# A change to a kernel

A Trainium2 kernel in raw Bass. Each change is traced through the code before it is run; then its result is given, and at the end why.

## The inputs

From the reference program:

~~~python
kernel_name = 'mk_flamingo_gated_d1_seqx_r4_4389c5'
~~~

The reference program's inputs, by name, type and shape:

~~~text
x: float32 [8, 256, 256]
ctx_1024: float32 [8, 256, 256]
mask_BxS2_bf1: bool [8, 256]
mask_BxSxS2_bf1: bool [8, 256, 256]
g_xattn: float32 [1]
g_ffn: float32 [1]
L0_xattn_Wq: float32 [256, 256]
L0_xattn_Wk: float32 [256, 256]
L0_xattn_Wv: float32 [256, 256]
L0_xattn_Wo: float32 [256, 256]
L0_xattn_bo: float32 [256]
L0_ffn_clip_x: float32 [1]
L0_ffn_clip_down: float32 [1]
L0_ffn_w_gate: float32 [704, 256]
L0_ffn_w_up: float32 [704, 256]
L0_ffn_w_down: float32 [256, 704]
~~~

## The kernel

This version passes the check below. Parts that the changes do not touch are left out, as marked.

~~~python
from contextlib import ExitStack
import concourse.bass as bass
from concourse import mybir
P = 128
ALU = mybir.AluOpType
ACT = mybir.ActivationFunctionType
AX = mybir.AxisListType
F32 = mybir.dt.float32
BF16 = mybir.dt.bfloat16
U8 = mybir.dt.uint8
MAGIC = 12582912.0
QMAX = 127.0
MASKED = 1e30
EPS = 1e-5
class Chain:
    def __init__(self, engine, sem):
        self.engine, self.sem, self.base, self.n = engine, sem, 0, 0
    def then(self, instruction):
        instruction.then_inc(self.sem, 1)
        self.n += 1
        return self.base + self.n
    def wait(self):
        self.engine.wait_ge(self.sem, self.base + self.n)
    def step(self, instruction):
        self.then(instruction)
        self.wait()
    def loop(self, i, per_iteration):
        self.before = self.base + self.n
        self.per = per_iteration
        self.base, self.n = self.before + i * per_iteration, 0
    def end(self, iterations):
        assert self.n == self.per, (self.n, self.per)
        self.base, self.n = self.before + iterations * self.per, 0
def flamingo_block(nc, x, ctx_in, mask_rows, mask_full, g_xattn, g_ffn, Wq, Wk, Wv, Wo, bo,
                   clip_x, clip_down, w_gate, w_up, w_down, out):
    B, S, E = x.shape
    I = w_gate.shape[0]
    H = 16
    D = E // H
    EC = E // P
    QC = S // P
    NT = B * QC
    T = B * S
    IC = -(-I // P)
    ILAST = I - (IC - 1) * P
    GROUPS = H // 4
# ... lines 47 to 49 left out
    KM = KR + 2
    HH = H // 2
    NCH = 4
    CW = T // NCH
    CT = CW // P
    PE_AT = {("pv", 3): H + 1, "max_tr": 1, ("back", 3): H + 3, ("pv", 0): 5, "att_tr": H + 5, "out": H + 7,
# ... lines 56 to 62 stand in the diff
    assert E == 2 * P and S == 2 * P and D == 16 and CW == 512
    scratch = nc.dram_tensor("qk_parts", (B, 2, 3, E, S), BF16).ap()
    x_dram = x.rearrange("b (c p) e -> p (b c) e", p=P)
    ctx_dram = ctx_in.rearrange("b (c p) e -> p (b c) e", p=P)
    out_dram = out.rearrange("b (c p) e -> p (b c) e", p=P)
    with ExitStack() as stack:
        def sb(name, shape, dt=F32):
            return stack.enter_context(nc.sbuf_tensor(name, shape, dt))
        def pb(name, shape, dt=F32):
            return stack.enter_context(nc.psum_tensor(name, shape, dt))
        def sem(name):
            return stack.enter_context(nc.semaphore(name))
        x_rows = sb("x_rows", [P, NT, E])
        w_t = sb("w_t", [P, 4, EC, E])
        v_all = sb("v_all", [P, NT, E])
        v_cur = sb("v_cur", [P, 2, QC, H, 2 * D])
        mask_u8 = sb("mask_u8", [P, NT, S], U8)
        mask_bias = sb("mask_bias", [P, NT, S], BF16)
        wgu_rows = sb("wgu_rows", [P, 2, IC, E])
        wd_rows = sb("wd_rows", [P, EC, I])
        wgu_b = sb("wgu_b", [P, 2, IC, E], BF16)
        wd_b = sb("wd_b", [P, EC, I], BF16)
        wgu_t = sb("wgu_t", [P, 2, EC, IC * P], BF16)
        wd_t = sb("wd_t", [P, IC, E], BF16)
# ... lines 87 to 89 left out
        tg_bo = sb("tg_bo", [P, E])
        wd_scale = sb("wd_scale", [P, E])
        wd_diag = sb("wd_diag", [P, EC, P])
        neg_max = sb("neg_max", [P, 2, QC, H])
        max_f = sb("max_f", [HH, 2, S])
        max_parts = sb("max_parts", [HH, 2, 2, S], BF16)
        rec = sb("rec", [P, 2, QC, 4])
        stats1 = sb("stats1", [P, 2, QC, 6])
        mv1 = sb("mv1", [P, 2, QC, 2])
        rs1 = sb("rs1", [P, 2, QC])
        newton = sb("newton", [P, 3, QC])
# ... lines 101 to 107 stand in the diff
        mask_sum = sb("mask_sum", [P, NT])
        mask_all = sb("mask_all", [P, 1])
        full_rows = sb("full_rows", [P, 1], mybir.dt.int32)
        pad_u8 = sb("pad_u8", [NT, P], U8)
        pad_f = sb("pad_f", [NT, P])
        magic = sb("magic", [P, 1])
        minus_masked = sb("minus_masked", [P, 1])
        poison = sb("poison", [P, NT])
        gate_x = sb("gate_x", [P, NT])
        w_amax = sb("w_amax", [P, 2 * IC + EC])
        w_scale = sb("w_scale", [P, 2 * IC + EC])
# ... lines 119 to 125 stand in the diff
        k_st = big[:, words:2 * words].bitcast(BF16).rearrange("p (a h s) -> p a h s", a=2, h=H)
        ctx_rows = big[:, 2 * words:2 * words + 2 * QC * E].rearrange("p (a c e) -> p a c e", a=2, c=QC)
        p_buf = big[:, 2 * words:2 * words + HH * QC * S].rearrange("p (h c s) -> p h c s", h=HH, c=QC)
        h_all = big[:, :].rearrange("p (c t) -> p c t", c=IC)
        arena = sb("arena", [P, 8192])
        used = [0]
        def part(size, first=False):
            used[0] = size if first else used[0] + size
            assert used[0] <= 8192
            return arena[:, used[0] - size:used[0]]
        w_rows = part(4 * EC * E, True).rearrange("p (w c e) -> p w c e", w=4, c=EC)
        xn = part(2 * QC * E).rearrange("p (a c e) -> p a c e", a=2, c=QC)
        xn_t = part(2 * EC * S).rearrange("p (a n) -> p a n", a=2)
        ctx_t = part(2 * EC * S).rearrange("p (a n) -> p a n", a=2)
        parts = part(2 * 2 * 3 * EC * S // 2).bitcast(BF16).rearrange("p (a w k n) -> p a w k n", a=2, w=2, k=3)
        resid = sb("resid", [P, 2, 2, EC * S])
# ... lines 142 to 148 stand in the diff
        silu = part(3 * CW).rearrange("p (a t) -> p a t", a=3)
        up_scaled = part(CW)
        h_round = wgu_rows[:].rearrange("p g c e -> p (g c e)").rearrange(
            "p (a c t) -> p a c t", a=CT, c=IC)
        hq = part(IC * T // 2, True).bitcast(BF16).rearrange("p (c t) -> p c t", c=IC)
# ... lines 154 to 182 left out
        a_done, max_done = sem("a_done"), sem("max_done")
        mt_done, mf_done, mp_done = sem("mt_done"), sem("mf_done"), sem("mp_done")
        s_done, exp_done = sem("s_done"), sem("exp_done")
        v_ready = sem("v_ready")
        pv_done, ot_done = sem("pv_done"), sem("ot_done")
# ... lines 188 to 198 stand in the diff
        pad_zero, h_scale_ready = sem("pad_zero"), sem("h_scale_ready")
        y_rounded, y_free, hq_ready = sem("y_rounded"), sem("y_free"), sem("hq_ready")
        down_done, y_scaled, out_ready = sem("down_done"), sem("y_scaled"), sem("out_ready")
        out_last = sem("out_last")
        dve_chain, pool_chain = sem("dve_chain"), sem("pool_chain")
        G, CLIP, TG, EXPC, SIG = (scal[:, n:n + 2] for n in (0, 2, 4, 6, 8))
        AMAX, S_X, INV_X, HMAX, S_H, INV_H, OUT_S, PSUM_, PALL, TMP, TMP2 = (scal[:, n:n + 1] for n in range(10, 21))
        block = stack.enter_context(nc.Block())
        def tiles(b):
            return slice(QC * b, QC * b + QC) if isinstance(b, int) else bass.ds(b * QC, QC)
        def tile(t):
            return slice(t, t + 1) if isinstance(t, int) else bass.ds(t, 1)
        def at_head(places, h, b, p, first=False, ahead=True):
            return [(what, b - 1, 1 - p) if at >= H else (what, b, p) for what, at in places.items()
                    if at == h + H and not first or at == h and (ahead or "next" not in what)]
        def leftover(places):
            return [what for what, at in sorted(places.items(), key=lambda x: x[1]) if at >= H]
        def w_load(queue, n, w):
            queue.dma_start(w_rows[:, n], w.rearrange("(c p) e -> p c e", p=P)).then_inc(w_in[n], 16)
        def ctx_load(queue, b):
            if b >= 2:
                queue.wait_ge(ct_done, b - 1)
            queue.dma_start(ctx_rows[:, b % 2], ctx_dram[:, tiles(b)]).then_inc(c_in[b % 2], 16)
        def product_free(n, c):
# ... lines 223 to 228 stand in the diff
            with engine.Fori(0, (last - first + 1) // 2) as i:
                step(i * 2 + first, first % 2, i)
                step(i * 2 + (first + 1), 1 - first % 2, i)
        @block.sync
        def _(sp):
            def x_load(b):
                if b >= 2:
                    sp.wait_ge(x_in[b % 2], 16 * (b // 2))
                sp.dma_start(x_rows[:, tiles(b)], x_dram[:, tiles(b)]).then_inc(x_in[b % 2], 16)
# ... lines 238 to 257 left out
            for b in range(5, B):
                x_load(b)
            w_load(sp, 3, Wo)
            def stack_load(b, p, half):
                h = slice(HH * half, HH * half + HH)
                parts_of = [scratch[tile(b), w].rearrange("a k (d h) s -> (a k d) h s", h=H) for w in range(2)]
# ... lines 264 to 273 left out
            for b in range(B):
# ... lines 275 to 281 left out
                if b + 4 < B:
                    ctx_load(sp, b + 4)
                if 1 <= b <= 4:
                    first, half = divmod(b - 1, 2)
                    sp.wait_ge(parts_out[first], 32)
                    stack_load(first, first, half)
            for p in range(2):
                sp.wait_ge(parts_out[p], 16 + 16 * B // 2)
            def step(b, p, i=None, ahead=True, after=True):
                max_rows(b, p, 1)
                if after:
                    sp.wait_ge(s_done, H * b + HH)
                    stack_load(b + 2, p, 0)
                if ahead:
                    max_rows(b + 1, 1 - p, 0)
                if after:
                    sp.wait_ge(s_done, H * b + H)
                    stack_load(b + 2, p, 1)
# ... lines 300 to 303 left out
            step(7, 1, ahead=False, after=False)
            with sp.Fori(0, B - 1) as b:
                sp.wait_ge(out_ready, b + 1)
                sp.dma_start(out_dram[:, tiles(b)], x_rows[:, tiles(b)]).then_inc(stored, 16)
            sp.wait_ge(out_last, 1)
            sp.dma_start(out_dram[:, tiles(B - 1)], x_rows[:, tiles(B - 1)]).then_inc(stored, 16)
            sp.wait_ge(stored, 16 * B)
        @block.gpsimd
        def _(pool):
# ... lines 313 to 320 left out
            pool.sem_inc(rs2_ready, 1)
            pool.memset(wd_t[ILAST:P, IC - 1], 0.0).then_inc(pad_zero, 1)
            pool.wait_ge(pad_zero, 1)
            def rstd(y, var, v, t, out):
                alone(pool)
                chain.step(pool.tensor_scalar(v, var, EPS, None, ALU.add))
                chain.step(pool.tensor_tensor(y, v, minus_half[:], ALU.pow))
                chain.step(pool.tensor_tensor(t, v, y, ALU.mult))
                chain.step(pool.tensor_tensor(v, t, y, ALU.mult))
                alone(pool)
                chain.step(pool.tensor_scalar(t, v, -0.5, 1.5, ALU.mult, ALU.add))
                alone(pool)
                return pool.tensor_tensor(out, y, t, ALU.mult)
# ... lines 334 to 336 left out
            def lo_parts(b, p):
                for w in range(2):
                    pool.wait_ge(mid_done, 2 * b + w + 1)
                    pool.tensor_tensor(parts[:, p, w, LO[w]], resid[:, p, w], parts[:, p, w, MID[w]],
                                       ALU.subtract).then_inc(lo_done, 1)
# ... lines 342 to 350 left out
            with pool.Fori(0, 2) as i:
                chain.loop(i, 10)
                project(i * 2, 0)
                project(i * 2 + 1, 1)
            chain.end(2)
            def v_copy(b, p):
                alone(pool)
                pool.tensor_copy(v_cur[:, p, :, :, 0:D],
                                 v_all[:, tiles(b)].rearrange("p c (h d) -> p c h d", h=H)).then_inc(v_ready, 1)
            def max_split(b, half):
                pool.wait_ge(mf_done, 2 * b + half + 1)
                alone(pool)
# ... lines 363 to 379 stand in the diff
                pool.tensor_tensor(x_rows[:, tiles(b)], x_rows[:, tiles(b)],
                                   tg_bo[:].unsqueeze(1).to_broadcast([P, QC, E]), ALU.add
                                   ).then_inc(x_res_ready, 1)
                if ahead:
# ... lines 384 to 393 stand in the diff
            lo_parts(6, 0)
            lo_parts(7, 1)
            pool.wait_ge(v_stored, B + 1)
# ... lines 397 to 433 stand in the diff
                                   ).then_inc(out_ready, 1)
        @block.scalar
        def _(act):
            ctx_load(act, 0)
            w_load(act, 1, Wk)
# ... lines 439 to 441 left out
            def weight_copy(n):
                act.wait_ge(w_tr, n + 1)
                src = spare[n % 2][:].rearrange("p (c f) -> p c f", c=EC)
                if n < 2:
                    for c in range(EC):
                        done = act.activation(w_t[:, n, c].rearrange("p (d h) -> p d h", d=D),
                                              src[:, c].rearrange("p (h d) -> p d h", d=D), ACT.Copy)
                else:
                    done = act.activation(w_t[:, n], src, ACT.Copy)
                done.then_inc(w_ready, 1)
            def xt_copy(b, p):
                act.wait_ge(xt_done, b + 1)
                act.activation(xn_t[:, p], bank_b[:, p], ACT.Copy).then_inc(xn_t_ready, 1)
            def project(b, p, j, ahead=True, pieces=(0, 0, 0)):
                for w, done in enumerate((q_done, k_done)):
# ... lines 457 to 459 left out
                    act.activation(parts[:, p, w, HI[w]], bank_a[:, w], ACT.Copy).then_inc(hi_done, 1)
                    if w == 0:
                        round_weights(pieces[0], pieces[1])
                for w in range(2):
                    act.wait_ge(res_done, 2 * b + w + 3)
                    act.activation(parts[:, p, w, MID[w]], resid[:, p, w], ACT.Copy).then_inc(mid_done, 1)
                    if w == 0:
                        act.wait_ge(v_done, b + 1)
                        act.activation(v_all[:, tiles(b)], bank_o[:].rearrange("p (c e) -> p c e", c=QC), ACT.Copy
                                       ).then_inc(v_stored, 1)
                if ahead:
# ... lines 471 to 478 left out
            def max_copy(b, half, start=False):
# ... lines 480 to 482 left out
                act.activation(max_f[:, half], bank_m[0:HH, 0:S], ACT.Copy).then_inc(mf_done, 1)
# ... lines 484 to 486 left out
            def round_weights(first, last):
                if last > first:
                    act.wait_ge(w_scaled, 1)
                for rows, n, r in weight_pieces[first:last]:
                    act.activation(rows, rows, ACT.Identity, scale=w_inv[0:r, n:n + 1], bias=magic[0:r]
                                   ).then_inc(w_rounded, 1)
            def mask_biases(b):
                act.wait_ge(mask_in, 16)
                t = bass.ds(b * (2 * QC), 2 * QC)
                act.activation(mask_bias[:, t], mask_u8[:, t], ACT.Identity, scale=MASKED, bias=minus_masked[:]
# ... lines 497 to 503 left out
            act.activation(EXPC, CLIP, ACT.Exp, scale=-1.0).then_inc(tanhs, 1)
# ... lines 505 to 509 left out
            project(6, 0, 3, ahead=False, pieces=(5, 8, 10))
            project(7, 1, 3, ahead=False, pieces=(10, 12, 14))
            def exp(b, h, start):
                act.wait_ge(s_done, H * b + h + 1)
                if not (start and h < HH):
                    act.wait_ge(pv_done, GROUPS * b + h // 4 - 1)
                act.activation(p_buf[:, h % HH], bank_a[:, h % 2].rearrange("p (c s) -> p c s", c=QC), ACT.Exp,
                               scale=SCALE).then_inc(exp_done, 1)
            def ot_copy(b, g, start=False):
# ... lines 519 to 521 left out
                act.activation(o_t[:, g % 2], bank_o[:, 0:S], ACT.Copy).then_inc(ot_done, 1)
            def att_copy(b):
                act.wait_ge(at_tr, b + 1)
                act.activation(att_t[:], bank_m[:].rearrange("p (c s) -> p c s", c=EC), ACT.Copy
                               ).then_inc(at_done, 1)
            def ffn_weights(n):
                act.wait_ge(wq_tr, n + 1)
                bank = bank_b[:, n % 2].bitcast(BF16)
                if n < 6:
                    g, c = n // 3, 2 * (n % 3)
                    w = min(2 * P, I - c * P)
                    act.activation(wgu_t[:, g, :, c * P:c * P + w],
                                   bank[:, 0:2 * EC * P].rearrange("p (k f) -> p k f", k=EC)[:, :, 0:w],
                                   ACT.Copy).then_inc(wq_ready, 1)
                elif n < 9:
                    c = 2 * (n - 6)
                    w = 2 if n < 8 else 1
                    act.activation(wd_t[:, c:c + w], bank[:, 0:w * E].rearrange("p (c e) -> p c e", c=w),
                                   ACT.Copy).then_inc(wq_ready, 1)
                else:
                    act.activation(wd_t[0:ILAST, IC - 1], bank[0:ILAST, 0:E], ACT.Copy).then_inc(wq_ready, 1)
            def other(what, b, start=False):
                if what == "max":
                    max_copy(b, 1, start)
                elif what == "next_max":
                    max_copy(b + 1, 0)
                elif what == "att":
# ... lines 549 to 551 left out
            def step(b, p, i=None, first=False, ahead=True):
                for h in range(H):
                    exp(b, h, first)
                    for what, of, _ in at_head(ACT_AT, h, b, p, first, ahead):
                        other(what, of, first)
                    if not ahead and h >= HH:
                        ffn_weights(h - HH)
            step(0, 0, first=True)
            pairs(act, 1, 6, step)
            step(7, 1, ahead=False)
            for what in leftover(ACT_AT):
                other(what, 7)
                if what == ("ot", 3):
# ... lines 565 to 570 stand in the diff
                act.activation(xq_t[:, :, bass.ds(n * CW, CW)],
                               bank_m[:].bitcast(BF16).rearrange("p (k t) -> p k t", k=EC), ACT.Copy
                               ).then_inc(xq_t_ready, 1)
            def silus(n, copy=True):
                for c in range(IC):
                    u = n * IC + c
                    r = P if c < IC - 1 else ILAST
                    act.wait_ge(gate_done, u + 1)
                    act.wait_ge(*product_free(n, c))
                    act.activation(silu[0:r, c % 3], bank_b[0:r, c % 3], ACT.Silu,
                                   scale=w_scale_x[0:r, c:c + 1]).then_inc(silu_done, 1)
                    if c in POOL_CHUNKS:
                        act.wait_ge(up_done, u + 1)
                        act.activation(up_scaled[:], bank_a[:, 0], ACT.Copy, scale=w_scale_x[:, IC + c:IC + c + 1]
# ... lines 585 to 594 stand in the diff
            silus(3, copy=False)
            act.wait_ge(h_scale_ready, 1)
            with act.Fori(0, NCH) as n:
                for q in range(CT):
                    t = n * CT + q
                    act.wait_ge(y_free, t + 1)
                    act.activation(h_round[:, q], h_all[:, :, bass.ds(t * P, P)], ACT.Identity,
                                   scale=INV_H, bias=magic[:]).then_inc(y_rounded, 1)
        @block.vector
        def _(dve):
# ... lines 605 to 607 left out
            dve.memset(magic[:], MAGIC).then_inc(consts, 1)
            dve.memset(ones_f[:], 1.0).then_inc(consts, 1)
            for s, n in ((res_done, 2), (v_stored, 1), (h_done, 2), (pool_h_done, 1), (y_free, CT), (y_scaled, 4)):
                dve.sem_inc(s, n)
            def stats(b, p, j):
                dve.wait_ge(x_in[p], j * 16 + 16)
                alone(dve)
                for c in range(QC):
                    chain.then(dve.bn_stats(stats1[:, p, c], x_rows[:, tile(b * QC + c)]))
                chain.wait()
                alone(dve)
# ... lines 619 to 621 left out
            def normalise(b, p):
                dve.wait_ge(rstd_done, b + 1)
                for c in range(QC):
                    done = dve.tensor_scalar(xn[:, p, c], x_rows[:, tile(b * QC + c)].squeeze(1),
                                             mv1[:, p, c, 0:1], rs1[:, p, c:c + 1], ALU.subtract, ALU.mult)
# ... lines 627 to 630 left out
            def maxima(b, p, h, bank):
                dve.wait_ge(a_done, H * b + h + 1)
                dve.tensor_reduce(neg_max[:, p, :, h], bank.rearrange("p (c s) -> p c s", c=QC),
                                  axis=AX.X, op=ALU.max, negate=True).then_inc(max_done, 1)
            def project(b, p, j, xs=True, st=True, heads=None):
# ... lines 636 to 639 left out
                for w in range(2):
                    dve.wait_ge(hi_done, 2 * b + w + 1)
                    dve.tensor_tensor(resid[:, p, w], bank_a[:, w], parts[:, p, w, HI[w]], ALU.subtract
# ... lines 643 to 651 left out
            def mask_sums(n):
                dve.wait_ge(mask_in, 16)
                t = bass.ds(n * (NT // 4), NT // 4)
                chain.then(dve.tensor_reduce(mask_sum[:, t], mask_u8[:, t], axis=AX.X, op=ALU.add))
            def weight_amax(g):
                dve.wait_ge(ffn_w_in, 80)
                chain.then(dve.tensor_reduce(w_amax[:, bass.ds(g * IC, IC - 1)], wgu_rows[:, tile(g), 0:IC - 1].squeeze(1),
                                             axis=AX.X, op=ALU.max, apply_absolute_value=True))
                chain.then(dve.tensor_reduce(w_amax[0:ILAST, bass.ds(g * IC + (IC - 1), 1)],
                                             wgu_rows[0:ILAST, tile(g), IC - 1].squeeze(1),
                                             axis=AX.X, op=ALU.max, apply_absolute_value=True))
            chain.step(dve.memset(w_amax[:], 1.0))
            chain.then(dve.memset(h_max[:], 0.0))
# ... lines 665 to 671 left out
            with dve.Fori(0, 2) as i:
                chain.loop(i, 8)
# ... lines 674 to 678 left out
            chain.end(2)
            dve.wait_ge(pad_in, 16)
            dve.tensor_copy(pad_f[:], pad_u8[:]).then_inc(pad_ready, 1)
            chain.wait()
            dve.tensor_reduce(mask_all[:], mask_sum[:], axis=AX.X, op=ALU.min).then_inc(all_ready, 1)
            project(4, 0, 2, heads=range(0, 4))
            chain.step(dve.tensor_reduce(w_amax[:, 2 * IC:], wd_rows[:], axis=AX.X, op=ALU.max, apply_absolute_value=True))
            chain.step(dve.tensor_scalar(w_scale[:], w_amax[:], 1.0 / QMAX, None, ALU.mult))
            dve.reciprocal(w_inv[:], w_scale[:]).then_inc(w_scaled, 1)
            project(5, 1, 2, st=False, heads=range(4, 8))
            dve.wait_ge(tanhs, 2)
            dve.tensor_scalar(tg_bo[:], tg_bo[:], TG[:, 0:1], None, ALU.mult).then_inc(tg_ready, 1)
            chain.step(dve.tensor_scalar(EXPC, EXPC, 1.0, None, ALU.add))
            chain.then(dve.reciprocal(SIG, EXPC))
            dve.wait_ge(full_counted, 1)
            chain.step(dve.tensor_tensor(poison[:], mask_sum[:], bank_o[:, 0:NT], ALU.min))
            chain.step(dve.reciprocal(poison[:], poison[:]))
            chain.step(dve.tensor_scalar(poison[:], poison[:], 0.0, None, ALU.mult))
            dve.tensor_reduce(PSUM_, poison[:], axis=AX.X, op=ALU.add).then_inc(poison_sum, 1)
            dve.tensor_scalar(gate_x[:], poison[:], TG[:, 0:1], None, ALU.add).then_inc(gate_ready, 1)
            dve.tensor_copy(full_rows[:], bank_o[:, NT:NT + 1]).then_inc(full_ready, 1)
# ... lines 700 to 702 left out
            def reciprocals(b, g):
                dve.wait_ge(ot_tr, GROUPS * b + g + 1)
                chain.then(dve.reciprocal(rec[:, g % 2], rows[:, :, :, D]))
            def divide(b, p, g):
                chain.wait()
                dve.tensor_tensor(att[:, p, :, 4 * D * g:4 * D * (g + 1)].rearrange("p c (h d) -> p c h d", h=4),
                                  rows[:, :, :, 0:D],
                                  rec[:, g % 2].unsqueeze(3).to_broadcast([P, QC, 4, D]), ALU.mult
                                  ).then_inc(nrm_done, 1)
            def residual(b):
                dve.wait_ge(x_res_ready, b + 1)
                dve.wait_ge(wo_done, b + 1)
                for c in range(QC):
                    t = tile(b * QC + c)
                    done = dve.scalar_tensor_tensor(x_rows[:, t].squeeze(1), bank_m[:, c * E:(c + 1) * E],
                                                    gate_x[:, t], x_rows[:, t].squeeze(1), ALU.mult, ALU.add)
                done.then_inc(x2_done, 1)
            def row_stats(b, c):
                dve.wait_ge(x2_done, b + 1)
                alone(dve)
# ... lines 723 to 742 stand in the diff
                          (wgu_b[0:ILAST, :, IC - 1], wgu_rows[0:ILAST, :, IC - 1]), (wd_b[:], wd_rows[:]))
                if u == 0:
                    dve.wait_ge(w_rounded, 2 * IC + EC)
                    for whole, rounded in ranges:
                        chain.then(dve.tensor_scalar(whole, rounded, -MAGIC, None, ALU.add))
                if u == 2:
                    chain.wait()
                    for whole, _ in ranges:
                        done = dve.tensor_scalar(whole, whole, QMAX, -QMAX - 1, ALU.min, ALU.max)
                    done.then_inc(w_whole, 1)
                if u == 3:
                    for c in range(EC):
                        done = dve.tensor_scalar(wd_diag[:, c], ident_f[:], w_scale[:, 2 * IC + c:2 * IC + c + 1],
                                                 None, ALU.mult)
                    done.then_inc(diag_ready, 1)
            def other(what, b, p):
                if what == "residual":
# ... lines 760 to 821 stand in the diff
            clip()
            up_banks = (bank_b[:, 3], bank_a[:, 0], bank_a[:, 1])
            dve.wait_ge(pad_zero, 2)
            def h_maximum(n, c):
                r, u = (P if c < IC - 1 else ILAST), n * IC + c
# ... lines 827 to 830 left out
                chain.then(dve.tensor_reduce(h_max[0:r, tile(u)], h_all[0:r, c, bass.ds(n * CW, CW)], axis=AX.X, op=ALU.max,
                                             apply_absolute_value=True))
            def products(n, ahead=False):
                for c, maxima_of in zip(DVE_CHUNKS, ((), (0,), (2, 1), (3,))):
# ... lines 835 to 837 left out
                    dve.scalar_tensor_tensor(h_all[0:r, c, bass.ds(n * CW, CW)], up_banks[c % 3][0:r],
                                             w_scale_x[0:r, IC + c:IC + c + 1], silu[0:r, c % 3],
                                             ALU.mult, ALU.mult).then_inc(h_done, 1)
                    for m in maxima_of:
                        h_maximum(n, m)
                    if ahead and c == 3:
                        quantise(n + 2, n)
                    if ahead and c == IC - 1:
# ... lines 846 to 848 left out
            with dve.Fori(0, 2) as n:
                chain.loop(n, IC + 1)
                products(n, ahead=True)
            chain.end(2)
            products(2)
            products(3)
            chain.wait()
            dve.tensor_reduce(TMP2, h_max[:], axis=AX.X, op=ALU.max).then_inc(amax_part, 1)
            dve.wait_ge(amax_spread, 2)
            chain.step(dve.tensor_reduce(HMAX, bank_m[:, 0:P], axis=AX.X, op=ALU.max))
            chain.step(dve.tensor_scalar(S_H, HMAX, SIG[:, 1:2], 1.0 / QMAX, ALU.mult, ALU.mult))
            dve.reciprocal(INV_H, S_H).then_inc(h_scale_ready, 1)
            chain.step(dve.tensor_scalar(OUT_S, S_H, TG[:, 1:2], None, ALU.mult))
            chain.then(dve.tensor_scalar(wd_scale[:], wd_scale[:], OUT_S, None, ALU.mult))
            def whole(b):
                def round_tile(i):
                    dve.wait_ge(y_rounded, i + 1)
                    dve.tensor_scalar(hq[:, :, i * P:(i + 1) * P], h_round[:, i % CT], -MAGIC, None, ALU.add
                                      ).then_inc(y_free, 1)
                def clip_tile(i):
                    t = slice(i * P, (i + 1) * P)
                    dve.wait_ge(y_free, i + CT + 1)
                    dve.tensor_scalar(hq[:, :, t], hq[:, :, t], QMAX, -QMAX - 1, ALU.min, ALU.max
# ... lines 872 to 880 left out
            def scale_down(b):
                if b == 0:
                    chain.wait()
                dve.wait_ge(down_done, b + 1)
                dve.tensor_tensor(v_all[:, tiles(b)], bank_b[:, b % 4].rearrange("p (c e) -> p c e", c=QC),
                                  wd_scale[:].unsqueeze(1).to_broadcast([P, QC, E]), ALU.mult
                                  ).then_inc(y_scaled, 1)
            for b in range(B):
# ... lines 889 to 891 left out
            scale_down(B - 2)
            scale_down(B - 1)
            dve.wait_ge(y_scaled, B + 4)
            dve.tensor_tensor(x_rows[:, tiles(B - 1)], x_rows[:, tiles(B - 1)], v_all[:, tiles(B - 1)], ALU.add
                              ).then_inc(out_last, 1)
        @block.tensor
        def _(pe):
            mm, tr = nc.tensor.matmul, nc.tensor.transpose
            pe.wait_ge(idents, 4)
            def weight_tr(n):
                pe.wait_ge(w_in[n], 16)
                for k in range(EC):
                    for f in range(EC):
                        done = tr(spare[n % 2][:, k * E + f * P:k * E + (f + 1) * P],
# ... lines 906 to 920 left out
            def max_tr(b, p, half, used):
                pe.wait_ge(*used)
                pe.wait_ge(max_done, H * b + HH * (half + 1))
# ... lines 924 to 928 left out
            def early_scores(h):
# ... lines 930 to 935 left out
                else:
                    pe.wait_ge(w_ready, 4)
                    pe.wait_ge(mask_ready, B // 2)
# ... lines 939 to 943 left out
            def project(b, p, j, ahead=True, heads=None):
                for w, (src, ready, done) in enumerate(((xn_t, xn_t_ready, q_done), (ctx_t, ctx_t_ready, k_done))):
                    pe.wait_ge(ready, b + 1)
                    pe.wait_ge(res_done, 2 * b + w + 1)
                    for f in range(EC):
                        for k in range(EC):
                            last = mm(bank_a[:, w, f * S:(f + 1) * S], w_t[:, w, k, f * P:(f + 1) * P],
                                      src[:, p, k * S:(k + 1) * S], start=(k == 0), stop=(k == EC - 1))
                    last.then_inc(done, 1)
# ... lines 953 to 958 left out
                for c in range(QC):
                    for k in range(EC):
                        last = mm(bank_o[:, c * E:(c + 1) * E], ctx_t[:, p, k * S + c * P:k * S + (c + 1) * P],
                                  w_t[:, 2, k], start=(k == 0), stop=(k == EC - 1))
                last.then_inc(v_done, 1)
                if heads:
                    early_scores(heads[2])
                if ahead:
# ... lines 967 to 976 left out
            with pe.Fori(0, 2) as i:
# ... lines 978 to 985 left out
            tr(bank_o[:, 0:NT], pad_f[:], ident_f[0:NT, 0:NT])
            mm(bank_o[:, NT:NT + 1], ones_f[:], mask_all[:], start=True, stop=True).then_inc(full_counted, 1)
            used = max_tr(0, 0, 0, (w_ready, 4))
            project(6, 0, 3, ahead=False, heads=range(8, 12))
            project(7, 1, 3, ahead=False, heads=range(12, 16))
            pe.wait_ge(ones_rows, 1)
            def ffn_weights(n):
                if n == 0:
                    pe.wait_ge(w_whole, 1)
                    pe.wait_ge(max_done, B * H)
# ... lines 996 to 1006 left out
                else:
                    cs = ((0, 1), (2, 3), (4,), (5,))[n - 6]
                    for a, c in enumerate(cs):
                        r = P if c < IC - 1 else ILAST
                        for f in range(EC):
                            done = tr(bank[0:r, a * E + f * P:a * E + (f + 1) * P],
                                      wd_b[:, f, c * P:c * P + r], ident_b[:])
                done.then_inc(wq_tr, 1)
            def attend(masked):
                def scores_for_max(b, p, j, h):
                    if h % HH == 0:
                        pe.wait_ge(stack_in[p][h // HH], 96 * j + 96)
                    pe.wait_ge(max_done, H * b + h - 3)
                    for c in range(QC):
# ... lines 1021 to 1023 left out
                        if masked:
                            done = mm(to, ident_b[:], mask_bias[:, tile(b * QC + c)].squeeze(1), start=False, stop=True)
                    done.then_inc(a_done, 1)
                def scores_for_exp(b, p, h, start=False):
                    if h % HH == 0:
                        pe.wait_ge(max_in[h // HH], 32 * b + 32)
                    if not (start and h < 2):
                        pe.wait_ge(exp_done, H * b + h - 1)
                    for k in range(QC):
# ... lines 1033 to 1035 left out
                        for c in range(QC if masked else 0):
                            done = mm(to[:, c * P:(c + 1) * P],
                                      mask_bias[:, tile(b * QC + c), k * P:(k + 1) * P].squeeze(1), ident_b[:],
                                      start=False, stop=(c == QC - 1))
                    done.then_inc(s_done, 1)
                def product_with_v(b, p, g, start=False):
                    if g == 0:
                        pe.wait_ge(v_ready, b + 1)
                    pe.wait_ge(exp_done, H * b + 4 * g + 4)
# ... lines 1045 to 1067 left out
                def project_out(b, used):
                    pe.wait_ge(*used)
                    pe.wait_ge(at_done, b + 1)
                    for c in range(QC):
                        for f in range(EC):
                            done = mm(bank_m[:, c * E:(c + 1) * E], att_t[:, f, c * P:(c + 1) * P], w_t[:, 3, f],
# ... lines 1074 to 1089 left out
                def step(b, p, j, used, first=False, ahead=True):
                    for h in range(H):
                        scores_for_exp(b, p, h, first)
                        if ahead:
                            scores_for_max(b + 1, 1 - p, j + p, h)
                        for what, of, q in at_head(PE_AT, h, b, p, first, ahead):
                            used = other(what, of, q, used, first)
                        if not ahead and h >= H // 2:
                            ffn_weights(h - H // 2)
                    return used
# ... lines 1100 to 1102 left out
                pe.wait_ge(res_done, 2 * B + 2)
                pe.wait_ge(v_stored, B + 1)
# ... lines 1105 to 1126 left out
            pe.wait_ge(poison_sum, 1)
            mm(bank_o[:, 0:E], ones_f[:], wd_diag[:].rearrange("p c e -> p (c e)"), start=True, stop=True)
            spread(bank_o[:, E:E + P], PSUM_).then_inc(diag_done, 1)
# ... lines 1130 to 1133 left out
            def xq_transpose(n):
                pe.wait_ge(xq_ready, n + 1)
# ... lines 1136 to 1143 left out
            def gate_up(n, ahead=True):
                pe.wait_ge(xq_t_ready, n + 1)
                for c in range(IC):
                    r, u = (P if c < IC - 1 else ILAST), n * IC + c
                    for g, (to, free, done) in enumerate((
# ... lines 1149 to 1152 left out
                        for k in range(EC):
                            last = mm(to, wgu_t[:, g, k, c * P:c * P + r], xq_t[:, k, bass.ds(n * CW, CW)],
                                      start=(k == 0), stop=(k == EC - 1))
                        last.then_inc(done, 1)
# ... lines 1157 to 1163 left out
            def down(n, p, i=None):
                for q in range(2):
                    b = n * 2 + q
                    pe.wait_ge(y_scaled, b + 1)
                    for c in range(QC):
                        pe.wait_ge(hq_ready, b * QC + c + 1)
                        for f in range(IC):
                            last = mm(bank_b[:, 2 * p + q, c * E:(c + 1) * E],
                                      hq[:, f, bass.ds(b * S + c * P, P)], wd_t[:, f],
                                      start=(f == 0), stop=(f == IC - 1))
                    last.then_inc(down_done, 1)
# ... lines 1175 to 1197 left out
~~~

## The check

Each version is built for the chip and then run in the instruction-level simulator with its race detector on. The run must end, and the outputs must be finite and agree with the reference within bounds. A version can fail by a data race, a semaphore race, a deadlock, NaN or inf, wrong values, a read of memory that it has not written, or a refusal by the build. The simulator fills memory that was never written with NaN and refuses most reads of bytes that still belong to an earlier tile. The race detector takes semaphore waits and drains, with what follows from them, as order. Queue order serves between TensorE's matmuls and transposes, except in the row-tile case below; on another engine it does not order a compute instruction's write after an earlier compute instruction's read, whatever the distance. It also counts as data races, when nothing orders them, two engines on one PSUM bank and 32-partition quadrant, reads included; two matmuls from different row tiles of one tiling mode into one bank and quadrant; and two Pool instructions in which different Q7 cores both read or both write the same 16 partitions, the cores being counted from each operand's start partition. A wait on an engine's compute instruction covers its earlier compute instructions. Most reads of SBUF or PSUM bytes last written under another tensor's name are refused, padding included.

## Change 1, to the kernel above

~~~diff
--- before.py
+++ after.py
@@ -56,7 +56,7 @@
              ("pv", 1): 9, "next_max_tr": 9, ("back", 0): 11, ("pv", 2): 13, ("back", 1): 13, ("back", 2): H}
     DVE_AT = {("rec", 0): 12, ("div", 0): 13, ("rec", 1): 14, ("div", 1): 14, ("rec", 2): H, ("div", 2): H + 1,
               ("div", 3): H + 5, ("rec", 3): H + 4, "residual": H + 8, ("stats", 0): H + 10, ("stats", 1): H + 11,
-              "means": H + 12, "row_max": H + 15}
+              "means": H + 12}
     ACT_AT = {("ot", 3): H + 1, "max": 1, ("ot", 0): 7, "att": H + 5, ("ot", 1): 11, "next_max": 9, ("ot", 2): 13}
     POOL_CHUNKS, DVE_CHUNKS = (1, 4), (0, 2, 3, 5)
     SCALE = float(D) ** -0.5
@@ -101,7 +101,6 @@
         minus_half = sb("minus_half", [P, QC])
         stats2 = sb("stats2", [P, QC, 6])
         mv2_now = sb("mv2_now", [P, QC, 2])
-        mv2 = sb("mv2", [P, NT, 2])
         rs2 = sb("rs2", [P, NT])
         row_max = sb("row_max", [P, NT])
         scal = sb("scal", [P, 24])
@@ -119,7 +118,6 @@
         w_inv = sb("w_inv", [P, 2 * IC + EC])
         w_scale_x = sb("w_scale_x", [P, 2 * IC])
         h_max = sb("h_max", [P, NCH * IC])
-        x_shift = sb("x_shift", [P, NT])
         big = sb("big", [P, IC * T])
         words = 2 * H * S // 2
         q_st = big[:, 0:words].bitcast(BF16).rearrange("p (a h s) -> p a h s", a=2, h=H)
@@ -142,7 +140,6 @@
         o_t = part(2 * S, True).rearrange("p (a s) -> p a s", a=2)
         att = part(2 * QC * E).rearrange("p (a c e) -> p a c e", a=2, c=QC)
         att_t = part(EC * S).rearrange("p (c s) -> p c s", c=EC)
-        centred = part(QC * E).rearrange("p (c e) -> p c e", c=QC)
         xq = part(2 * CT * E, True).rearrange("p (a t e) -> p a t e", a=2, t=CT)
         xq_b = part(CT * E // 2).bitcast(BF16).rearrange("p (t e) -> p t e", t=CT)
         xq_t = part(EC * T // 2).bitcast(BF16).rearrange("p (c t) -> p c t", c=EC)
@@ -188,11 +185,11 @@
         ot_tr, nrm_done = sem("ot_tr"), sem("nrm_done")
         at_tr, at_done = sem("at_tr"), sem("at_done")
         wo_done, x_res_ready, x2_done = sem("wo_done"), sem("x_res_ready"), sem("x2_done")
-        means_done, centre_done = sem("means_done"), sem("centre_done")
+        means_done, hat_done = sem("means_done"), sem("hat_done")
         row_done = sem("row_done")
         rs2_ready, amax_part, amax_spread, scale_ready = (
             sem("rs2_ready"), sem("amax_part"), sem("amax_spread"), sem("scale_ready"))
-        poison_sum, x_over_scale = sem("poison_sum"), sem("x_over_scale")
+        poison_sum, x_over_scale, last_hat = sem("poison_sum"), sem("x_over_scale"), sem("last_hat")
         xq_ready, xq_tr, xq_t_ready = sem("xq_ready"), sem("xq_tr"), sem("xq_t_ready")
         pool_h_done, up_copied, pool_x = sem("pool_h_done"), sem("up_copied"), sem("pool_x")
         gate_done, up_done, silu_done, h_done = sem("gate_done"), sem("up_done"), sem("silu_done"), sem("h_done")
@@ -223,6 +220,8 @@
             if c in POOL_CHUNKS:
                 return pool_h_done, 2 * n + (c // 3 + 1)
             return h_done, 4 * n + (DVE_CHUNKS.index(c) + 1)
+        def hats(n):
+            return v_all[:, n * CT:(n + 1) * CT].rearrange("p t e -> p (t e)")
         def alone(engine):
             engine.sem_inc(carrier, 1)
         def pairs(engine, first, last, step):
@@ -363,17 +362,19 @@
                 chain.step(pool.tensor_copy(max_parts[:, half, 0], max_f[:, half]))
                 pool.tensor_tensor(max_parts[:, half, 1], max_f[:, half], max_parts[:, half, 0],
                                    ALU.subtract).then_inc(mp_done, 1)
-            def second_norm(b, centre=True):
+            def second_rstd(b):
                 pool.wait_ge(means_done, b + 1)
                 alone(pool)
-                if centre:
-                    pool.tensor_tensor(centred[:], x_rows[:, tiles(b)],
-                                       mv2_now[:, :, 0:1].to_broadcast([P, QC, E]), ALU.subtract
-                                       ).then_inc(centre_done, 1)
-                alone(pool)
-                chain.step(pool.tensor_copy(mv2[:, tiles(b)], mv2_now[:]))
                 rstd(newton[:, 2], mv2_now[:, :, 1], newton[:, 0], newton[:, 1], rs2[:, tiles(b)]).then_inc(rs2_ready, 1)
-            def step(b, p, i=None, first=False, ahead=True):
+            def hat(b):
+                pool.wait_ge(v_ready, b + 1)
+                pool.wait_ge(rs2_ready, b + 2)
+                for c in range(QC):
+                    t = tile(b * QC + c)
+                    done = pool.tensor_scalar(v_all[:, t].squeeze(1), x_rows[:, t].squeeze(1), mv2_now[:, c, 0:1],
+                                              rs2[:, t], ALU.subtract, ALU.mult)
+                done.then_inc(hat_done, 1)
+            def step(b, p, i=None, first=False, early=False, ahead=True):
                 if not first:
                     pool.wait_ge(max_in[1], 32 * b)
                 max_split(b, 1)
@@ -384,10 +385,13 @@
                     if not first:
                         pool.wait_ge(pv_done, GROUPS * b)
                     v_copy(b + 1, 1 - p)
+                if not early:
+                    hat(b - 2)
+                if ahead:
                     pool.wait_ge(max_in[0], 32 * (b + 1))
                     max_split(b + 1, 0)
                 if not first:
-                    second_norm(b - 1)
+                    second_rstd(b - 1)
             project(4, 0)
             lo_parts(5, 1)
             max_split(0, 0)
@@ -397,37 +401,33 @@
             pool.wait_ge(consts, 1)
             v_copy(0, 0)
             pool.wait_ge(tg_ready, 1)
-            step(0, 0, first=True)
-            with pool.Fori(0, 3) as i:
-                chain.loop(i, 16)
-                step(i * 2 + 1, 1)
-                step(i * 2 + 2, 0)
-            chain.end(3)
+            step(0, 0, first=True, early=True)
+            step(1, 1, early=True)
+            for b in range(2, B - 1):
+                step(b, b % 2)
             step(7, 1, ahead=False)
-            second_norm(B - 1, centre=False)
+            hat(B - 2)
+            second_rstd(B - 1)
             pool.wait_ge(rs2_ready, B + 1)
             pool.wait_ge(pv_done, GROUPS * B)
             pool.memset(h_all[ILAST:P, IC - 1], 0.0).then_inc(pad_zero, 1)
             pool.wait_ge(pad_zero, 2)
-            def over_scale(n, tiles_of):
-                for t in tiles_of:
-                    i = n * CT + t
-                    done = pool.tensor_scalar(xq[:, n % 2, t], x_rows[:, i], mv2[:, i, 0:1], rs2[:, i:i + 1],
-                                              ALU.subtract, ALU.mult)
-                done.then_inc(pool_x, 1)
+            def over_scale(n):
+                pool.tensor_scalar(xq[:, n % 2].rearrange("p t e -> p (t e)"), hats(n), INV_X, MAGIC, ALU.mult, ALU.add
+                                   ).then_inc(pool_x, 1)
             pool.wait_ge(scale_ready, 1)
+            pool.wait_ge(last_hat, 1)
             pool.wait_ge(xq_ready, 1)
-            over_scale(2, (0, 1))
-            over_scale(2, (2, 3))
+            over_scale(2)
             for n in range(NCH):
                 for m, c in enumerate(POOL_CHUNKS):
                     pool.wait_ge(silu_done, n * IC + c + 4)
                     pool.wait_ge(up_copied, 2 * n + m + 1)
                     pool.tensor_tensor(h_all[:, c, n * CW:(n + 1) * CW], up_scaled[:], silu[:, 1], ALU.mult
                                        ).then_inc(pool_h_done, 1)
-                    if n == 0:
+                    if n == 0 and m == 0:
                         pool.wait_ge(xq_ready, 2)
-                        over_scale(3, (2 * m, 2 * m + 1))
+                        over_scale(3)
             with pool.Fori(0, B - 1) as b:
                 pool.wait_ge(y_scaled, b + 5)
                 pool.tensor_tensor(x_rows[:, tiles(b)], x_rows[:, tiles(b)], v_all[:, tiles(b)], ALU.add
@@ -565,6 +565,12 @@
                     ffn_weights(8)
                     ffn_weights(9)
             act.activation(scal[:, 21:22], magic[:], ACT.Silu)
+            act.wait_ge(rs2_ready, B + 1)
+            act.wait_ge(row_done, B)
+            for c in range(QC):
+                t = (B - 1) * QC + c
+                done = act.activation(v_all[:, t], v_all[:, t], ACT.Copy, scale=rs2[:, t:t + 1])
+            done.then_inc(last_hat, 1)
             act.wait_ge(scale_ready, 1)
             def xq_copy(n):
                 act.wait_ge(xq_tr, n + 1)
@@ -585,10 +591,8 @@
                                        ).then_inc(up_copied, 1)
                     if c == 3 and copy:
                         xq_copy(n + 1)
-            for t in range(CT):
-                done = act.activation(xq[:, 1, t], x_rows[:, CT + t], ACT.Identity, scale=rs2[:, CT + t:CT + t + 1],
-                                      bias=x_shift[:, CT + t:CT + t + 1])
-            done.then_inc(x_over_scale, 1)
+            act.activation(xq[:, 1].rearrange("p t e -> p (t e)"), hats(1), ACT.Identity, scale=INV_X, bias=magic[:]
+                           ).then_inc(x_over_scale, 1)
             xq_copy(0)
             with act.Fori(0, NCH - 1) as n:
                 silus(n)
@@ -723,20 +727,28 @@
                 chain.then(dve.bn_stats(stats2[:, c], x_rows[:, tile(b * QC + c)]))
             def row_means(b):
                 chain.wait()
-                dve.wait_ge(rs2_ready, b + 1)
+                if isinstance(b, int):
+                    dve.wait_ge(rs2_ready, b + 1)
+                    if b:
+                        dve.wait_ge(hat_done, b)
+                else:
+                    dve.wait_ge(hat_done, b)
                 alone(dve)
                 for c in range(QC):
                     done = dve.bn_aggr(mv2_now[:, c], stats2[:, c])
                 done.then_inc(means_done, 1)
             def row_maxima(b):
-                if isinstance(b, int) and b == B - 1:
-                    dve.wait_ge(means_done, B)
-                    for c in range(QC):
-                        done = dve.tensor_scalar(centred[:, c], x_rows[:, b * QC + c], mv2_now[:, c, 0:1], None,
-                                                 ALU.subtract)
-                    done.then_inc(centre_done, 1)
-                dve.wait_ge(centre_done, b + 1)
-                dve.tensor_reduce(row_max[:, tiles(b)], centred[:], axis=AX.X, op=ALU.max, apply_absolute_value=True
+                dve.wait_ge(hat_done, b + 1)
+                dve.tensor_reduce(row_max[:, tiles(b)], v_all[:, tiles(b)], axis=AX.X, op=ALU.max,
+                                  apply_absolute_value=True).then_inc(row_done, 1)
+            def last_row_maxima():
+                dve.wait_ge(means_done, B)
+                dve.wait_ge(v_ready, B)
+                for c in range(QC):
+                    chain.then(dve.tensor_scalar(v_all[:, (B - 1) * QC + c], x_rows[:, (B - 1) * QC + c], mv2_now[:, c, 0:1], None,
+                                                 ALU.subtract))
+                chain.wait()
+                dve.tensor_reduce(row_max[:, tiles(B - 1)], v_all[:, tiles(B - 1)], axis=AX.X, op=ALU.max, apply_absolute_value=True
                                   ).then_inc(row_done, 1)
             def whole_weights(u):
                 ranges = ((wgu_b[:, :, 0:IC - 1], wgu_rows[:, :, 0:IC - 1]),
@@ -760,62 +772,62 @@
                     residual(b)
                 elif what == "means":
                     row_means(b)
-                elif what == "row_max":
-                    row_maxima(b)
                 elif what[0] == "stats":
                     row_stats(b, what[1])
                 elif what[0] == "rec":
                     reciprocals(b, what[1])
                 else:
                     divide(b, p, what[1])
-            def step(b, p, first=False, ahead=True):
+            def step(b, p, first=False, early=False, ahead=True):
                 for h in range(H):
                     for what, of, q in at_head(DVE_AT, h, b, p, first):
                         other(what, of, q)
+                    if h == H - 2 and not early:
+                        row_maxima(b - 2)
                     if ahead:
                         maxima(b + 1, 1 - p, h, bank_b[:, h % 4])
                     elif h % 2:
                         whole_weights(h // 2)
-            step(0, 0, first=True)
-            with dve.Fori(0, 3) as i:
+            step(0, 0, first=True, early=True)
+            step(1, 1, early=True)
+            with dve.Fori(0, 2) as i:
                 chain.loop(i, 12)
-                step(i * 2 + 1, 1)
                 step(i * 2 + 2, 0)
-            chain.end(3)
+                step(i * 2 + 3, 1)
+            chain.end(2)
+            step(6, 0)
             step(7, 1, ahead=False)
             for what in leftover(DVE_AT):
+                if what == "residual":
+                    row_maxima(B - 2)
                 other(what, 7, 1)
+            last_row_maxima()
             dve.wait_ge(diag_done, 1)
             chain.step(dve.tensor_reduce(PALL, bank_o[:, E:E + P], axis=AX.X, op=ALU.add))
             chain.then(dve.tensor_tensor(SIG[:, 0:1], SIG[:, 0:1], PALL, ALU.add))
             dve.tensor_copy(wd_scale[:], bank_o[:, 0:E]).then_inc(wd_scale_ready, 1)
             dve.wait_ge(rs2_ready, B + 1)
             dve.wait_ge(row_done, B)
-            chain.step(dve.tensor_tensor(row_max[:], row_max[:], rs2[:], ALU.mult))
+            last = slice((B - 1) * QC, B * QC)
+            chain.step(dve.tensor_tensor(row_max[:, last], row_max[:, last], rs2[:, last], ALU.mult))
             dve.tensor_reduce(TMP, row_max[:], axis=AX.X, op=ALU.max).then_inc(amax_part, 1)
-            def quant_scale(amax, sigmoid, scale, inverse):
-                chain.step(dve.tensor_scalar(scale, amax, sigmoid, 1.0 / QMAX, ALU.mult, ALU.mult))
-                chain.step(dve.reciprocal(inverse, scale))
             dve.wait_ge(amax_spread, 1)
             chain.step(dve.tensor_reduce(AMAX, bank_m[:, 0:P], axis=AX.X, op=ALU.max))
-            quant_scale(AMAX, SIG[:, 0:1], S_X, INV_X)
-            chain.step(dve.tensor_scalar(rs2[:], rs2[:], INV_X, None, ALU.mult))
-            dve.scalar_tensor_tensor(x_shift[:], mv2[:, :, 0], -1.0, rs2[:], ALU.mult, ALU.mult).then_inc(scale_ready, 1)
+            chain.step(dve.tensor_scalar(S_X, AMAX, SIG[:, 0:1], 1.0 / QMAX, ALU.mult, ALU.mult))
+            dve.reciprocal(INV_X, S_X).then_inc(scale_ready, 1)
+            dve.wait_ge(scale_ready, 1)
             def quantise(n, a):
                 dve.wait_ge(xq_tr, n)
                 if isinstance(n, int):
                     dve.wait_ge(x_over_scale, 1)
                 else:
-                    dve.wait_ge(pool_x, n * 2 - 2)
-                chain.then(dve.tensor_scalar(xq_b[:], xq[:, tile(a)].squeeze(1), MAGIC, MAGIC, ALU.add, ALU.subtract))
+                    dve.wait_ge(pool_x, n - 1)
+                chain.then(dve.tensor_scalar(xq_b[:], xq[:, tile(a)].squeeze(1), -MAGIC, QMAX, ALU.add, ALU.min))
             def clip():
                 chain.wait()
-                dve.tensor_scalar(xq_b[:], xq_b[:], QMAX, -QMAX - 1, ALU.min, ALU.max).then_inc(xq_ready, 1)
-            for t in range(CT):
-                chain.then(dve.tensor_scalar(xq[:, 0, t], x_rows[:, t], mv2[:, t, 0:1], rs2[:, t:t + 1],
-                                             ALU.subtract, ALU.mult))
-            chain.wait()
-            chain.then(dve.tensor_scalar(xq_b[:], xq[:, 0], MAGIC, MAGIC, ALU.add, ALU.subtract))
+                dve.tensor_scalar(xq_b[:], xq_b[:], -QMAX - 1, None, ALU.max).then_inc(xq_ready, 1)
+            chain.step(dve.tensor_scalar(xq[:, 0].rearrange("p t e -> p (t e)"), hats(0), INV_X, MAGIC, ALU.mult, ALU.add))
+            chain.then(dve.tensor_scalar(xq_b[:], xq[:, 0], -MAGIC, QMAX, ALU.add, ALU.min))
             chain.then(dve.tensor_scalar(w_scale_x[:], w_scale[:, 0:2 * IC], S_X, None, ALU.mult))
             clip()
             quantise(1, 1)
~~~

### Trace

1. The hunks in order.
- `DVE_AT` loses `"row_max": H + 15`.
- `mv2`, `x_shift` and `centred` go. `centred` was the last part of its arena stage, and the next `part(..., True)` restarts the offset.
- `centre_done` becomes `hat_done`; `last_hat` is added. `hats(n)` views `v_all` tiles 4n..4n+3 as [P, 1024].
- Pool: `second_rstd`, `hat(b)`, a `step` with `early`, unrolled steps 2..6, tail `hat(B - 2)`, and `over_scale` as one instruction.
- Act: scales the last block of `v_all` by `rs2`; xq tile 1 comes from `hats(1)`.
- DVE: `row_means` waits, `row_maxima`, `last_row_maxima`, the loop shape, the scale chain, and `quantise`/`clip` in a new order.

2. Sizes: B=8, S=256, QC=2, NT=16, T=2048, CW=512, CT=4, IC=6 (ILAST<128), H=16. `hats(n)` has 4*256=1024 columns, equal to `xq[:, a]` flattened. Shapes agree, and SBUF use shrinks.

3. Chain counts. Pool formerly ran `chain.loop(i, 16)` for two steps. The unrolled steps now use integer `base + n`, so no per-iteration count is asserted. On DVE `chain.loop(i, 12)` covers two steps: each has 4 `rec` and 2 `stats`, so 6 per step and 12 per pair; `row_maxima`, `maxima` and `residual` add none. `assert self.n == self.per` holds.

4. Does the DVE parity work? The loop runs `step(i*2+2, 0)` and `step(i*2+3, 1)` for i=0,1: b=2,3,4,5; then 6 and 7. Pool runs 0, 1, 2..6, 7. Inside the DVE Fori, b is an expression; `row_maxima(b - 2)` uses `tiles` through `bass.ds` and `wait_ge(hat_done, b - 2 + 1)`. Expressions of this sort already appear, such as `H * b + h + 1`.

5. `hat` and `rs2_ready` values. Pool starts with `sem_inc(rs2_ready, 1)`, so after `second_rstd(b)` the value is b+2. `hat(b)` waits `rs2_ready >= b+2`, so `rs2` of b is complete. Pool step s runs `hat(s-2)` and then `second_rstd(s-1)`. Step 2: hat(0), rstd(1). Step 7: hat(5), rstd(6); tail: hat(6), rstd(7). Thus every hat(b) follows rstd(b), and `mv2_now` must still hold b at hat(b).

6. Is `mv2_now` overwritten early? DVE `row_means(b)` waits `hat_done >= b`, meaning hat(b-1) has completed; for b=0 only `rs2_ready >= 1`, already given. For integer b=1, `rs2_ready >= 2` and `hat_done >= 1`. In the loop only `hat_done >= b` is waited on; hat(b-1) itself waited for `rs2_ready >= b+1`, so the Newton reads of `mv2_now` follow through it. The WAR is ordered.

7. Deadlock test. "means" sits at H+12, so `row_means(b)` runs in DVE step b+1 at h=12, when `first` is false. In DVE step 2 at h=12, `row_means(1)` waits hat_done 1 = hat(0), done in Pool step 2 before its `second_rstd(1)`. Pool step 2 first performs max_split(2,1), the `tg_bo` addition, v_copy(3) after `pv_done >= 8` (GROUPS*b, all of block 1), and then hat(0).
Does `v_copy(3)` depend on DVE step 2 past h=12? `pv_done >= 8` needs block 1's pv 3, placed at H+1, so it is PE step 2 at h=1. PE needs `max_done` of block 3 heads with `H*b + h - 3` slack, which DVE supplies up to h=11 before the wait. hat(0) also waits `v_ready >= 1` and `rs2_ready >= 2`; rstd(0) is in Pool step 1, after means(0), DVE step 1 h=12. Nothing cycles.

8. Before that, Pool step 1 ran `max_split(2, 0)`, which waits `mf_done` from "next_max" of step 1 at Act h=9, fed by "next_max_tr" at PE step 1 h=9. This transposes maxima of heads 0..7 of block 2, produced by h=7 in DVE step 1. Then `max_split(b,1)` in step 2 needs "max" at Act h=1 with PE `max_tr` at h=1. All precede h=12 of DVE step 2.

9. `row_maxima(b-2)` at h=14 of DVE step b waits `hat_done >= b-1`, hat(b-2). At h=12 `row_means(b-1)` already waited for `hat_done >= b-1`. The same value, so no new block. For step 7 (`ahead=False`): row_maxima(5) needs hat(5), in Pool step 7 under `if not early`, which does not require `ahead`. At leftover, "residual" is met: row_maxima(6) waits hat_done 7 = hat(6) in the Pool tail, which needs `rs2_ready >= 8` from rstd(6) in Pool step 7, and that needs means(6), DVE step 7 h=12. That one waits hat_done 6 = hat(5), Pool step 7. It closes.
"residual" in `leftover` is H+8, and `rec`/`div` at H+4, H+5 come earlier; "means" follows with `hat_done >= 7`. Consistent.

10. `v_all` reuse. hat(b) writes `v_all` tiles of b, read earlier by `v_copy(b)` on Pool itself. It waits `v_ready >= b+1`. `v_copy(0)` increments `v_ready` to 1 provided no initial increments exist; the printed `sem_inc` list gives `v_stored`, not `v_ready`, and PE's `v_ready, b + 1` agrees with one per block. The WAR is thereby ordered. Does anything else read block b of `v_all`? PE reads `v_cur`; `y_scaled` writes come in `scale_down` far later. For block 7, `last_row_maxima` waits `v_ready >= 8`, which covers v_copy(7).

11. `hat` reads `x_rows` after the residual. `rs2_ready >= b+2` implies means_done b+1, and stats on DVE after `x2_done`. RAW closed. Do two `tensor_scalar` instructions on Pool in a row collide by Q7 core? Each uses full 128 partitions at the same start, so core k touches only its own slice. The scalars `rs2[:, t]` are [P, 1] and `t` is a slice. `done.then_inc` only marks the second, and a wait covers the earlier one.

12. `alone(pool)` precedes several Pool writes, e.g. in `second_rstd`; `hat` has none. Its role looks like a gap instruction (`sem_inc(carrier, 1)`), placed before several operations. Could `hat` need it? Its operands and ordering come through explicit waits on `v_ready` and `rs2_ready`, and these waits already sit before it. `second_rstd`'s rewriting of `rs2[:, tiles(b)]` touches other columns than hat's.
Newton buffers: `newton[:, 0]`, `[:, 1]`, `[:, 2]` are rewritten at rstd(b) after the last rstd's final op, which read t and y. Previously `rs2_ready, b + 1` was waited in `row_means` for every b, then means_done ordered Pool. Now hat(b-1) waited `rs2_ready >= b+1` on Pool itself. For b=1 the integer branch keeps the wait. Closed.

13. `last_row_maxima`: subtract into `v_all` block 7 with `chain.then` twice, `chain.wait()`, then reduce with `row_done`. `mv2_now` holds block 7 since means(7). `row_done` counts: 0..5 in steps 2..7, 6 in leftover, 7 last: 8 = B. DVE multiplies `row_max[:, last]` by `rs2`, matching |x-mean|*rs2; other columns already hold hats. `rs2` is positive, so order is sound.

14. Act scales block 7 after `rs2_ready >= 9` and `row_done >= 8`; in place, per-partition scale, Copy. The DVE reduce read is covered by row_done. `act.activation(v_all[:, t], ...)` has t an integer: shape [P, E]. Fine.

15. Readers of `hats`. DVE `hats(0)` covers blocks 0,1; `row_done` only shows DVE reads, but `hat_done` waits on DVE cover hat(0), hat(1). Act reads `hats(1)`, blocks 2,3, after `scale_ready`, which DVE issues after all hat waits. Pool `over_scale(2)` reads its own blocks 4,5: `hat` was Pool's and it waits `scale_ready`. `over_scale(3)` includes block 7 from Act: `last_hat` is waited. INV_X is ordered by `scale_ready`, and DVE waits on it itself. `hats(3)` is read before `scale_down` overwrites? `scale_down` follows `quantise(3)`, whose `pool_x` wait covers it; Act's read is covered by `x_over_scale`.

16. `pool_x`: one per over_scale, n=2 gives 1, n=3 gives 2. `quantise(n+2)` in the loop waits `n - 1`: 1 for 2, 2 for 3. Right. Over `xq` slot reuse: over_scale(2) writes slot 0 after `xq_ready >= 1` (DVE clip of 0), over_scale(3) slot 1 after `xq_ready >= 2`. The Pool loop's m==0 placement: chunk 1's silu, then `xq_ready` 2, which comes from quantise(1) before products. No cycle: products(0) at c=3 needs over_scale(2), already done.

17. Numerics: hat*INV_X + MAGIC stored in fp32 rounds, then `-MAGIC` and min 127 into bf16, then max -128. Integers to about 128 are exact in bf16; values stay within about ±127 times the sigmoid factor. If the clip factor makes values larger, min is applied before bf16, and below -128 the max acts later: rounding to bf16 cannot cross -128. The Act path with scale and bias rounds once against Pool's step; the fp32 store or internal rounding gives slight ties only.

18. Aliasing: `xq` stage in the arena overlays o_t, att, att_t, none from `centred`. DVE writes `xq[:, 0]` (arena 0..1023), overlaying `o_t` (512) and part of `att`. Old readers finished before `wo_done`, waited in residual(7). Act's `xq[:, 1]` and Pool's come after `scale_ready`. `xq_b` at 2048.. overlays att_t read by PE in project_out, covered by `wo_done`.

19. Weighing: the riskiest new access is `row_means` overwriting `mv2_now` while Pool's `hat` reads it; `dve.wait_ge(hat_done, b)` closes it. The next is the in-place scaling of block 7, closed by `row_done` and `last_hat`. The left-out lines around `scores`, `ot` and `quantise` placement carry some residual doubt. The forecast is a pass.

Verdict before the run: it passes the check (chance of passing: 77 in 100).

### Result

The version passed the check. It also gave the right result on a Trainium2 chip.

## Why change 1 passed

A near version failed with a data race:

~~~text
RaceCondition: Single-core race (core 0)
READ(arena) without proper synchronization with prior op WRITE(arena) which is DVE instruction #356, but this READ is only synchronized with DVE instructions through #355.
Prior Instruction I-2601 : DVE TensorScalarPtr wait:S[means_done]>=8 out=[dt.float32@arena_set+2048:[[8192, 128], [1, 256]]] in=[dt.float32@x_rows_set+3584:[[4096, 128], [1, 256]], dt.float32@mv2_now_set:[[4, 128], [1, 1]]] op0=AluOpType.subtract reverse0=False op1=AluOpType.bypass reverse1=False apply_transpose=False is_tensor_scalar_addr=False is_scalar_tensor_tensor=False is_tensor_tensor_scan=False negate_second_output=False  update:S[dve_chain]++1
[cut]
~~~

From that version to this one (the hunks that bear on the fault; 3 others are left out):

~~~diff
--- before.py
+++ after.py
@@ -572,7 +567,8 @@
             act.activation(scal[:, 21:22], magic[:], ACT.Silu)
             act.wait_ge(rs2_ready, B + 1)
+            act.wait_ge(row_done, B)
             for c in range(QC):
                 t = (B - 1) * QC + c
-                done = act.activation(v_all[:, t], centred[:, c], ACT.Copy, scale=rs2[:, t:t + 1])
+                done = act.activation(v_all[:, t], v_all[:, t], ACT.Copy, scale=rs2[:, t:t + 1])
             done.then_inc(last_hat, 1)
             act.wait_ge(scale_ready, 1)
@@ -748,9 +744,10 @@
             def last_row_maxima():
                 dve.wait_ge(means_done, B)
+                dve.wait_ge(v_ready, B)
                 for c in range(QC):
-                    chain.then(dve.tensor_scalar(centred[:, c], x_rows[:, (B - 1) * QC + c], mv2_now[:, c, 0:1], None,
+                    chain.then(dve.tensor_scalar(v_all[:, (B - 1) * QC + c], x_rows[:, (B - 1) * QC + c], mv2_now[:, c, 0:1], None,
                                                  ALU.subtract))
                 chain.wait()
-                dve.tensor_reduce(row_max[:, tiles(B - 1)], centred[:], axis=AX.X, op=ALU.max, apply_absolute_value=True
+                dve.tensor_reduce(row_max[:, tiles(B - 1)], v_all[:, tiles(B - 1)], axis=AX.X, op=ALU.max, apply_absolute_value=True
                                   ).then_inc(row_done, 1)
             def whole_weights(u):
~~~

The place to check is block 7's mean-subtracted rows, written by DVE and scaled by Act. DVE subtracts the mean into `v_all[:, (B - 1) * QC + c]`; `chain.wait()` precedes the reduce that raises `row_done`. Act issues `act.wait_ge(row_done, B)` before its in-place `ACT.Copy`. `row_done` rises once per block, so 8 means the reduce, and the subtractions before it, have finished. That covers both Act's read of the subtraction and its overwrite of what the reduce reads. `dve.wait_ge(v_ready, B)` orders DVE's write after `v_copy(7)`.

The near version's Act waited only for `rs2_ready`. Its chain runs from `row_means(7)` raising `means_done` through Pool's `rstd`, so it covers DVE only up to that increment. The message agrees: I-2601 waits `S[means_done]>=8`, reads `x_rows` at 3584 (tile 14, so c=0) and writes `arena` at 2048, which is `centred` (512 + 1024 + 512 before it). The reader is synchronised through #355, and the write is #356. The reader is cut off; it is likely Act's scaling copy from `centred[:, c]`.

The deciding rule, from the message and from the code's separate engine queues, is that a wait covers an engine's instructions only up to the increment it follows. The version passed in the simulator and gave the right result on a chip.

The trace in hindsight. Step 14 decided it, with step 13 counting `row_done` to 8: "The DVE reduce read is covered by row_done".

False steps. Step 6, "for integer b=1", and step 12, "For b=1 the integer branch keeps the wait": `row_means(1)` runs inside `dve.Fori`, where b is an expression, so only `hat_done >= 1` is waited on; that still covers rstd(0) through hat(0). Step 17, "±127 times the sigmoid factor": the bound is 127 divided by it, since `S_X` is AMAX * SIG / 127. Step 18, "`xq_b` at 2048.. overlays att_t": `att_t` spans 1536 to 2047, under `xq[:, 1]`.

Step 12's role for `alone` was a guess. The result settles step 19's doubt about left-out lines for this run.

To carry over. When a change makes a second engine read or rescale a buffer in place, check that its wait follows the last instruction that writes or reads those bytes, not an earlier increment of the same producer such as the statistics before it.
